# A change to a kernel

A Trainium2 kernel in raw Bass. Each change is traced through the code before it is run; then its result is given, and at the end why.

## The inputs

The reference program's inputs, by name, type and shape:

~~~text
x: float32 [16, 256, 128]
ctx_1024: float32 [16, 64, 128]
fside_BxSxS2_0: float32 [16, 256, 64]
mask_BxS2_ik0: int32 [16, 64]
mask_1x1xSxS2_ik0: int32 [1, 1, 256, 64]
mask_SxS2_bk1: bool [256, 64]
mask_BxS2_bf0: bool [16, 64]
g_xattn: float32 [4]
g_ffn: float32 [4]
L0_xattn_Wq_w: float32 [128, 128]
L0_xattn_Wq_b: float32 [128]
L0_xattn_Wk_w: float32 [128, 128]
L0_xattn_Wk_b: float32 [128]
L0_xattn_Wv_w: float32 [128, 128]
L0_xattn_Wv_b: float32 [128]
L0_xattn_Wo_w: float32 [128, 128]
L0_xattn_Wo_b: float32 [128]
L0_ffn_gate_w: float32 [8, 128]
L0_ffn_W1: float32 [8, 128, 512]
L0_ffn_b1: float32 [8, 512]
L0_ffn_W2: float32 [8, 512, 128]
L0_ffn_b2: float32 [8, 128]
L0_ffn_sW1: float32 [128, 512]
L0_ffn_sb1: float32 [512]
L0_ffn_sW2: float32 [512, 128]
L0_ffn_sb2: float32 [128]
L1_xattn_w_q: float32 [128, 128]
L1_xattn_b_q: float32 [128]
L1_xattn_w_k: float32 [128, 128]
L1_xattn_b_k: float32 [128]
L1_xattn_w_v: float32 [128, 128]
L1_xattn_b_v: float32 [128]
L1_xattn_w_o: float32 [128, 128]
L1_xattn_b_o: float32 [128]
L1_ffn_weight: float32 [128, 128]
L2_xattn_Wq: float32 [128, 128]
L2_xattn_bq: float32 [128]
L2_xattn_Wk: float32 [128, 128]
L2_xattn_bk: float32 [128]
L2_xattn_Wv: float32 [128, 128]
L2_xattn_bv: float32 [128]
L2_xattn_Wo: float32 [128, 128]
L2_xattn_bo: float32 [128]
L2_ffn_w_gate: float32 [128, 16]
L2_ffn_w_noise: float32 [128, 16]
L2_ffn_W1: float32 [16, 128, 256]
L2_ffn_b1: float32 [16, 256]
L2_ffn_W2: float32 [16, 256, 128]
L2_ffn_b2: float32 [16, 128]
L3_xattn_Wq: float32 [128, 128]
L3_xattn_bq: float32 [128]
L3_xattn_Wk: float32 [128, 128]
L3_xattn_bk: float32 [128]
L3_xattn_Wv: float32 [128, 128]
L3_xattn_bv: float32 [128]
L3_xattn_Wo: float32 [128, 128]
L3_xattn_bo: float32 [128]
L3_ffn_switch_w: float32 [128, 8]
L3_ffn_switch_b: float32 [8]
L3_ffn_w1: float32 [8, 128, 512]
L3_ffn_b1: float32 [8, 512]
L3_ffn_w2: float32 [8, 512, 128]
L3_ffn_b2: float32 [8, 128]
~~~

## The kernel

This version passes the check below. Parts that the changes do not touch are left out, as marked.

~~~python
from contextlib import ExitStack
import numpy as np
import concourse.bass as bass
from concourse import mybir
ALU = mybir.AluOpType
ACT = mybir.ActivationFunctionType
AXX = mybir.AxisListType.X
AXXY = mybir.AxisListType.XY
F32 = mybir.dt.float32
I32 = mybir.dt.int32
U32 = mybir.dt.uint32
U8 = mybir.dt.uint8
P = 128
B, S, SK, D = 16, 256, 64, 128
NH, DK = 16, 8
NT = B * S // P
CH = 4
NC = NT // CH
CT = CH * P
QT = S // P
GH = 4
NG = NH // GH
NP = NH // 2
LAYERS = 4
E0, F0 = 8, 512
CHOICES = (2, 1)
HT = NT // 2
HALF = tuple(c * HT + E0 - 1 for c in CHOICES)
GROUPS = tuple(2 * -(-tiles // CH) for tiles in HALF)
ROWS = max(GROUPS) // 2 * CT
# ... lines 31 to 40 left out
NV = 2 * DK + 2
VW = B * NP * NV
NS = 6
RT3 = 5 * HT * E0 + 2 * (HT // 2 + HT) * E0
# ... lines 45 to 48 left out
        self.sem, self.base = sem, base
# ... lines 50 to 68 left out
def build(nc, ins, out, sorted_x, sorted_y, sorted_z, token_y):
    ctx = ExitStack()
    with ctx:
# ... lines 72 to 75 left out
        def sem(name):
            return ctx.enter_context(nc.semaphore(name))
# ... lines 78 to 122 left out
        xrows = sb("xrows", [P, NT, D])
# ... lines 124 to 145 left out
        pen1, pkp = (xrows[:, k * NT // 4:(k + 1) * NT // 4, :].rearrange("p t d -> p (t d)").rearrange("p (b k) -> p b k", b=B) for k in range(2))
        fetched = xrows
# ... lines 148 to 158 left out
        rows = sb("rows", [P, NT * 2], I32)
# ... lines 160 to 170 left out
        fourT = xrows[:].rearrange("p t d -> p (t d)").rearrange("p (s k n) -> p s k n", s=2, k=4)
# ... lines 172 to 174 left out
        rows_high = xrows[:].rearrange("p t d -> p (t d)")[:, 0:(NC - LOW) * CH * ZW].rearrange("p (t d) -> p t d", d=ZW)
# ... lines 176 to 178 left out
        rt3 = [ctxz[:, h * RT3:h * RT3 + 5 * HT * E0].rearrange("p (k t e) -> p k t e", k=5, e=E0) for h in range(2)]
        upto3 = [ctxz[:, h * RT3 + 5 * HT * E0:(h + 1) * RT3].rearrange("p (k t e) -> p k t e", k=2, e=E0) for h in range(2)]
        ended3 = [ctxz[0:1, h * RT3 + 5 * HT * E0:h * RT3 + 5 * HT * E0 + HALF[1] * E0].rearrange("p (n e) -> p n e", e=E0) for h in range(2)]
        on = vraw[:].rearrange("p s d -> p (s d)")
        onT = attnT[:].rearrange("p s d -> p (s d)")
        rc = sb("rc", [P, NH, 2])
        lna = sb("lna", [P, 2, CH, 2])
        lnd = sb("lnd", [P, 2, CH])
        lnr = sb("lnr", [P, 2, CH])
        lnb = sb("lnb", [P, 2, CH])
        lna0 = sb("lna0", [P, NC // 2, CH, 2])
        lnd0, lnr0, lnb0, lnh0 = (sb(name, [P, NC // 2, CH]) for name in ("lnd0", "lnr0", "lnb0", "lnh0"))
        lnh = sb("lnh", [P, 2, CH])
        bvs = rden[:].rearrange("p s k -> p (s k)")
        psS = pb("psS", (P, NG, 512))
        psT = pb("psT")
        psM = pb("psM")
        psO = pb("psO", (P, 2, 512))
        psV, psB, psY = psO[:, 0, :], psO[:, 1, :], psM[:]
        moe_out = [psO, psS[:, 2:4, :]]
        ld = {n: sem("ld_" + n) for n in "x0 x1 first att0 ctx const attw mask ffn0 ffn1 ffn2 ffn3 gate zero blank".split()}
        def stages(prefix, steps, n):
            sems = {k: sem(f"{prefix}_{k}") for k in steps}
            return [{k: Count(sems[k], per_stage * before) for k, per_stage in steps.items()} for before in range(n)]
        ln = stages("ln", LN_STEPS, len(LN_PLACE))
        LN = {n: Stage(**ln[k]) for n, k in LN_PLACE.items()}
        AT = [Stage(**stages("att", ATT_STEPS, 1)[0])]
        FF = [Stage(**stages(f"ffn{n}", dict.fromkeys(names.split(), 0), 1)[0])
              for n, names in enumerate((FFN_NAMES, "", "", FFN_NAMES))]
        s_stat = sem("stats")
        s_rn = sem("rstd_steps")
        s_setup = sem("setup")
        s_pen = sem("penalties")
        s_tg = sem("tanh_gates")
        s_vz = sem("vblk_preset")
        s_bv = sem("value_bias_spread")
        s_add, s_max, s_shift = sem("biased"), sem("row_max"), sem("shifted")
        s_t, s_pT, s_pv = sem("probs_turned"), sem("probs_turned_kept"), sem("values_weighted")
        s_oT, s_oN, s_rc, s_on = sem("sums_kept"), sem("outputs_turned"), sem("sums_inverted"), sem("outputs_scaled")
        s_ont, s_onT, s_y, s_res = sem("heads_turned"), sem("heads_kept"), sem("projected"), sem("attention_added")
        s_qp, s_qT, s_s, s_kv = sem("queries"), sem("queries_kept"), sem("scores"), sem("keys_values_kept")
        s_first, s_part, s_bn1, s_bnq, s_bnf = sem("first_inverse_stds"), sem("half_chunks_combined"), sem("stats_after_experts"), sem("stats_for_queries"), sem("stats_for_ffn")
        s_lnp, s_xn = sem("norm_steps"), sem("normed")
        s_xq, s_xf = sem("normed_for_queries_kept"), sem("normed_for_ffn_kept")
        s_rstd = sem("inverse_stds")
        s_b0, s_bs = sem("first_bias_added"), sem("shared_bias_added")
        s_bx, s_b2 = sem("attention_bias_added"), sem("expert_bias_added")
        s_full, s_free = sem("shared_bank_filled"), sem("shared_bank_read")
        s_up, s_relu = sem("four_up"), sem("four_relu")
        s_one = sem("value_ones_preset")
        s_four = sem("four_setup")
        s_rt = [sem("route0")]
        s_lg = [sem("logits0")]
        s_gates = [sem("gates0"), sem("gates3")]
# ... lines 233 to 240 stand in the diff
        s_tw = sem("ternary_steps")
        s_ws = sem("ternary_sum")
        s_out = sem("out")
        block = ctx.enter_context(nc.Block())
        def tile_of(b, qt):
            return b * QT + qt
        def group_size(r, g):
            n = GROUPS[r] // 2
            return HALF[r] - (n - 1) * CH if g % n == n - 1 else CH
        def first_tile(r, g):
            n = GROUPS[r] // 2
            return g // n * HALF[r] + g % n * CH
        SINGLE = GROUPS[1] - 2
        def outputs_before(g):
            return min(g, SINGLE) + sum(group_size(1, k) for k in range(SINGLE, g))
        def moe_sync(sp_):
            q, n = FF[0], GROUPS[0] // 2
            def load(h, g, s, first):
                if not first:
                    sp_.wait_ge(*q.xgt(h * n + g - 1))
                sp_.dma_start(xg[:, s].rearrange("p (t d) -> p t d", t=CH), sorted_x[h][bass.ds(g * CT, CT), :].rearrange("(t p) d -> p t d", p=P)).then_inc(s_xl[0][s], 16)
            def store(h, g, s, size=CH):
# ... lines 263 to 269 stand in the diff
                    for s in range(2):
                        store(0, n - 2 + s, s, group_size(0, n - 2 + s))
                with sp_.Fori(1, n // 2) as i:
                    for s in range(2):
                        load(h, i * 2 + s, s, False)
                        store(h, i * 2 + s - 2, s)
            for s in range(2):
                store(1, n - 2 + s, s, group_size(0, n - 2 + s))
        def scattered(slot, g):
            return 16 * sum(group_size(1, k) for k in range(slot, g, YS))
        def last_moe_sync(sp_):
            q, n = FF[3], GROUPS[1] // 2
            def load(g):
                if g > 1:
                    sp_.wait_ge(*q.xgt(g - 1))
                sp_.dma_start(xg[:, g % 2].rearrange("p (t d) -> p t d", t=CH),
                              sorted_z[g // n][g % n * CT:(g % n + 1) * CT, 0:D].rearrange("(t p) d -> p t d", p=P)).then_inc(s_xl[1][g % 2], 16)
            def tokens_of(h):
                sp_.dma_start(ids[:, h, :], sorted_z[h][0:HALF[1] * P, D:D + 1].bitcast(I32).rearrange("(t p) o -> p (t o)", p=P), allow_slow_non_contiguous=True).then_inc(s_ids[h], 16)
            def outputs_of(h):
                for k in range(YS):
                    sp_.wait_ge(s_ys[k], scattered(k, (h + 1) * n))
                for cc in range(NC // 2):
                    sp_.dma_start(fetched[:, h * HT + cc * CH:h * HT + (cc + 1) * CH, :],
                                  token_y[h][cc * CT:(cc + 1) * CT, :].rearrange("(t p) d -> p t d", p=P)).then_inc(s_yl[cc], 16)
            for h in range(2):
                sp_.wait_ge(s_sc[1][h], HT * 16)
                load(h * n)
                load(h * n + 1)
                tokens_of(h)
                for g in range(2, n):
                    load(h * n + g)
                    if h and g == 3:
                        outputs_of(0)
            outputs_of(1)
        @block.sync
        def _(sp_):
            sp_.dma_start(ident[:], ins["ident"]).then_inc(ld["first"], 16)
            for h in range(2):
                sp_.dma_start(x[:, h * HT:(h + 1) * HT, :], ins["x"][h * HT * P:(h + 1) * HT * P].rearrange("(t p) d -> p t d", p=P)).then_inc(ld[f"x{h}"], 16)
            sp_.dma_start(wat[:, 0], ins["wat"][0].rearrange("w i o -> i w o")).then_inc(ld["att0"], 16)
            sp_.dma_start(hmask[:], ins["hmask"]).then_inc(ld["first"], 16)
            sp_.dma_start(bqk[:], ins["bqk"]).then_inc(ld["att0"], 16)
            sp_.wait_ge(s_setup, 2)
            for h in range(2):
                sp_.dma_start(bvh[64 * h:64 * h + 64, h * D // 2:(h + 1) * D // 2],
                              ins["bv"][h].partition_broadcast(P // 2)).then_inc(ld["att0"], 16)
            sp_.dma_start(bo0[:], ins["bo"][0].partition_broadcast(P)).then_inc(ld["att0"], 16)
            sp_.dma_start(bo[:], ins["bo"].partition_broadcast(1)).then_inc(ld["att0"], 16)
# ... lines 319 to 349 left out
            with sp_.Fori(0, ROWS // CT) as g:
                for h in range(2):
                    sp_.dma_start(sorted_x[h][bass.ds(g * CT, CT), :].rearrange("(t p) d -> p t d", p=P), zeros.rearrange("p (t d) -> p t d", t=CH)).then_inc(ld["zero"], 16)
# ... lines 353 to 365 left out
        def statistics(n, tile, count):
            for t in range(count):
                nc.vector.bn_stats(st[:, bass.ds(tile + t, 1), :], x[:, bass.ds(tile + t, 1), :]).then_inc(s_bn1 if n == 2 else s_stat, 1)
        def ln_vector(dve, n):
            q = LN[n]
            if n == 0:
                for h in range(2):
                    dve.wait_ge(ld[f"x{h}"], 16)
                    statistics(0, h * HT, HT)
# ... lines 375 to 396 left out
            for c in range(NC):
                for t in range(c * CH, c * CH + CH - 1):
                    op = nc.vector.tensor_scalar(xrows[:, t, :], x[:, t, :], mean[:, t:t + 1], y[:, t:t + 1], ALU.subtract, ALU.mult)
                op.then_inc(q.xn.sem, 1)
        def first_norm_scalar(act, evac_queries):
            q = LN[0]
            def normalise(c):
                t = c * CH + CH - 1
                nc.scalar.activation(xrows[:, t, :], x[:, t, :], ACT.Identity, bias=vr[:, 2, t:t + 1], scale=vr[:, 1, t:t + 1]).then_inc(q.xa.sem, 1)
# ... lines 406 to 421 left out
        def first_norm_tensor(pe, queries, scores):
            q = LN[0]
            def chunk(c):
# ... lines 425 to 428 left out
                for t in range(CH):
                    mm = nc.tensor.transpose(psO[:, c % 2, t * P:(t + 1) * P], xrows[:, c * CH + t, :], ident[:])
# ... lines 431 to 457 left out
        def normalise_chunk(act, c):
            act.wait_ge(s_dev, c + 1)
            for t in range(CH):
                op = nc.scalar.activation(xrows[:, c * CH + t, :], x[:, c * CH + t, :], ACT.Identity, bias=lnb[:, c % 2, t:t + 1], scale=lnr[:, c % 2, t:t + 1])
            op.then_inc(s_nr, 1)
        def turn_chunk(pe, c):
# ... lines 464 to 466 left out
            for t in range(CH):
                mm = nc.tensor.transpose(psT[:, t * P:(t + 1) * P], xrows[:, c * CH + t, :], ident[:])
# ... lines 469 to 479 left out
        def att_tensor(pe, l):
            q = AT[l]
            def queries(b):
                nc.tensor.matmul(psM[:, 0:S], wat[:, l, 0, :], xnT[:, bass.ds(b * S, S)], start=True, stop=True).then_inc(q.qp.sem, 1)
            def keys_values(b, s):
                nc.tensor.matmul(psM[:, S:S + SK], wat[:, l, 1, :], ctxz[:, bass.ds(b * 2 * SK + SK, SK)], start=True, stop=True)
                for h in range(2):
                    at = S + SK + h * D // 2
                    mm = nc.tensor.matmul(psM[:, at:at + D // 2], ctxz[:, b * 2 * SK + (1 - h) * SK:b * 2 * SK + (3 - h) * SK],
                                          wat[:, l, 2, h * D // 2:(h + 1) * D // 2], start=True, stop=True)
                mm.then_inc(q.kv.sem, 1)
            def keep_clock(bank, count):
                for _ in range(count):
# ... lines 493 to 618 left out
        def att_vector(dve, l):
# ... lines 620 to 634 left out
            def sum_rows(u, j, early):
# ... lines 636 to 639 left out
                rows = sp[:, j, :].rearrange("p (e k a) -> p k e a", e=2, a=NP)
                nc.vector.tensor_reduce(rd, rows, AXXY, ALU.add).then_inc(q.esum.sem, 1)
                dve.wait_ge(*q.esum(u + 1))
                nc.vector.reciprocal(rd, rd).then_inc(q.erec.sem, 1)
            def residual(u, qt, k):
# ... lines 645 to 647 left out
                xt = x[:, bass.ds(u, 1), :].rearrange("p a d -> p (a d)")
# ... lines 649 to 733 left out
        def route_vector(dve, added):
# ... lines 735 to 743 left out
            choices = [oh1, oh2][:CHOICES[r]]
# ... lines 745 to 761 left out
            h, g = HT // 2, E0 // 2
# ... lines 763 to 768 left out
            for d in (1, 2, 4, 8):
                step(nc.vector.tensor_tensor(upto[:, 1 - src, :, h:], upto[:, src, :, h:], upto[:, src, :, h - d:h + HT - d], ALU.add))
                src = 1 - src
            total = upto[:, src, :, h + HT - 1, :]
            many = tmp.rearrange("p t e -> p (t e)").rearrange("p (h e k) -> p h e k", h=2, e=E0)
            step(nc.vector.tensor_tensor(many, total.rearrange("p h e -> p h e ()").broadcast_to([P, 2, E0, HT]),
                                         first_row[:, 0:HT].rearrange("p (a c k) -> p a c k", a=1, c=1).broadcast_to([P, 2, E0, HT]), ALU.is_gt))
# ... lines 776 to 781 left out
            step(nc.vector.tensor_tensor(cnt4, ps[:, 0], upto[:, src, :, h - 1:h + HT - 1], ALU.add))
            for half in range(2):
                step(nc.vector.scalar_tensor_tensor(cnt4[:, half], tsum[:, st_, half, g - 1:g + E0 - 1].rearrange("p e -> p () e").broadcast_to([P, HT, E0]),
                                                    float(P), cnt4[:, half], ALU.mult, ALU.add))
            for k, oh in enumerate(choices):
                step(nc.vector.tensor_tensor(tmp, cnt, oh, ALU.mult))
                step(nc.vector.tensor_reduce(idx, tmp, AXX, ALU.add))
                step(nc.vector.tensor_copy(rows[:, 0:NT * CHOICES[r]].rearrange("p (t c) -> p t c", c=CHOICES[r])[:, :, k], idx))
# ... lines 790 to 827 left out
        def route_parts(dve, h):
# ... lines 829 to 834 left out
            m, sm, idx = (rs[:, k, h * HT:(h + 1) * HT] for k in range(3))
            upto, ended, ts = upto3[h], ended3[h], tsum[:, :, h]
            hh, g, src = HT // 2, E0 // 2, 0
            ps = psB[:, 0:2 * HT * E0].rearrange("p (w t e) -> p w t e", w=2, e=E0)
            def over(v):
                return v.rearrange("p (t e) -> p t e", e=1).broadcast_to([P, HT, E0])
            iota = iota8[:, :].rearrange("p (t e) -> p t e", t=1).broadcast_to([P, HT, E0])
# ... lines 842 to 849 left out
            def rank():
# ... lines 851 to 855 left out
                for d in (1, 2, 4, 8):
                    step(nc.vector.tensor_tensor(upto[:, 1 - src, hh:], upto[:, src, hh:], upto[:, src, hh - d:hh + HT - d], ALU.add))
                    src = 1 - src
                nc.vector.tensor_tensor(cnt, ps[:, 0], upto[:, src, hh - 1:hh + HT - 1], ALU.add).then_inc(s_free, 1)
                many = tmp.rearrange("p t e -> p (t e)").rearrange("p (e k) -> p e k", e=E0)
                step(nc.vector.tensor_tensor(many, upto[:, src, hh + HT - 1, :].rearrange("p e -> p e ()").broadcast_to([P, E0, HT]),
                                             first_row[:, 0:HT].rearrange("p k -> p () k").broadcast_to([P, E0, HT]), ALU.is_gt))
                step(nc.vector.tensor_reduce(ts[:, 0, g:], many, AXX, ALU.add))
            def place_rows():
# ... lines 865 to 869 left out
                step(nc.vector.scalar_tensor_tensor(cnt, ts[:, st_, g - 1:g + E0 - 1].rearrange("p e -> p () e").broadcast_to([P, HT, E0]),
# ... lines 871 to 873 left out
                step(nc.vector.tensor_copy(rows[:, h * HT:(h + 1) * HT], idx))
# ... lines 875 to 883 left out
            def gates():
# ... lines 885 to 887 left out
                step(nc.vector.tensor_scalar(pw[:, 0, h * HT:(h + 1) * HT], sm, tg[:, LAYERS + 3:LAYERS + 4], None, ALU.mult))
# ... lines 889 to 950 left out
        def moe_tensor(pe, r, norm_of_last=None, logits_of_last=None, ranks_of_second=None):
            q, nf = FF[3 * r], F0 // P
            def transpose_group(g):
                pe.wait_ge(s_xl[r][g % 2], (g // 2 + 1) * 16)
# ... lines 955 to 974 left out
                mm.then_inc(q.y.sem, 1)
            if r == 0:
                pe.wait_ge(s_rt[r], ROWS_AT[r])
                pe.wait_ge(*q.x(NC))
            transpose_group(0)
            last = None
            for g in range(GROUPS[r]):
                pe.wait_ge(*q.xgT(g + 1))
                for t in range(group_size(r, g)):
                    j = first_tile(r, g) + t
                    up(j, g % 2, t)
                    if last:
                        down(*last)
                    last = (j, g % 2, t)
                    if t == 0 and g > 1 and not (r and g >= SINGLE):
                        pe.wait_ge(*q.ye(g - 1))
                    if t == 1 and g + 1 < GROUPS[r]:
                        transpose_group(g + 1)
                    if r and j == 0:
                        norm_of_last(pe)
                    if r and j == 1:
                        logits_of_last(pe)
                    if r and j == RANK_TILE:
                        ranks_of_second(pe)
            down(*last)
        def moe_scalar(act, r, keep_last=None):
            q, nf = FF[3 * r], F0 // P
            func = ACT.Gelu if r == 0 else ACT.Gelu_apprx_tanh
            def evac_group(g):
                act.wait_ge(*q.xgt(g + 1))
                if g > 1:
                    act.wait_ge(*q.up(first_tile(r, g - 1)))
                nc.scalar.activation(xgT[:, g % 2, 0:group_size(r, g) * P], psT[:, 0:group_size(r, g) * P], ACT.Copy).then_inc(q.xgT.sem, 1)
            def gelu(j):
                act.wait_ge(*q.up(j + 1))
                if j > 1:
                    act.wait_ge(*q.y(j - 1))
                for f in range(nf):
                    op = nc.scalar.activation(hs[:, j % 2, f, :], psS[:, j % 2, f * P:(f + 1) * P], func, bias=b1copy[:, j % 4, f:f + 1])
                op.then_inc(q.act.sem, 1)
            evac_group(0)
            for g in range(GROUPS[r]):
                for t in range(group_size(r, g)):
                    gelu(first_tile(r, g) + t)
                    if r and g == t == 0:
                        keep_last(act)
                    if t == 1 and g + 1 < GROUPS[r]:
                        evac_group(g + 1)
# ... lines 1023 to 1029 stand in the diff
                for t in range(CH):
                    xt = x[:, bass.ds(c * CH + t, 1), :].rearrange("p a d -> p (a d)")
                    y = fetched[:, (cc * CH + t) * nch + n, :] if nch == 2 else fetched[:, c * CH + t, :]
                    op = nc.vector.scalar_tensor_tensor(xt, y, pw[:, n, bass.ds(c * CH + t, 1)], xt, ALU.mult, ALU.add)
                op.then_inc(q.x.sem if n == nch - 1 else q.ix.sem, 1)
            if r == 0:
                dve.wait_ge(*q.x(NC + c + 1))
                statistics(2, c * CH, CH)
        def combine_last(dve, h, cc):
            dve.wait_ge(s_yl[cc], (h + 1) * 16)
            for t in range(h * HT + cc * CH, h * HT + (cc + 1) * CH):
                op = nc.vector.scalar_tensor_tensor(x[:, t, :], fetched[:, t, :], pw[:, 0, t:t + 1], x[:, t, :], ALU.mult, ALU.add)
            op.then_inc(FF[3].x.sem, 1)
        def moe_vector(dve, r, take_last=None, choose_second=None, rank_second=None, place_second=None, second_gates=None):
            l, nch = 3 * r, CHOICES[r]
            q = FF[l]
            def copy_weights(j):
                g = next(k for k in range(GROUPS[r]) if j < first_tile(r, k) + group_size(r, k))
                s, t = g % 2, j - first_tile(r, g)
                e = dve.value_load(expert[0:1, bass.ds(j, 1)], min_val=0, max_val=E0 - 1)
                if j > 3:
                    dve.wait_ge(*q.y(j - 3))
                if t == 0 and g > 1:
                    dve.wait_ge(*q.ye(outputs_before(g - 1) if r else g - 1))
                nc.vector.tensor_copy(wcopy[:, j % 4, 0].rearrange("p f n -> p (f n)"), w1[:, bass.ds(e, 1), :].rearrange("p a n -> p (a n)"))
                nc.vector.tensor_copy(b1copy[:, j % 4, :], b1[:, r, bass.ds(e, 1), :].rearrange("p a n -> p (a n)"))
                nc.vector.tensor_copy(b2copy[:, s, t, :], b2[:, bass.ds(e, 1), :].rearrange("p a n -> p (a n)"))
                nc.vector.tensor_copy(wcopy[:, j % 4, 1], w2[:, bass.ds(e, 1), :, :].rearrange("p a f n -> p (a f) n")).then_inc(q.copied.sem, 1)
            def output_of_one(g, t):
                n = group_size(1, g)
                dve.wait_ge(*q.y(first_tile(1, g) + t + 1))
                if t == 0:
                    dve.wait_ge(*q.copied(first_tile(1, g) + n))
                    dve.wait_ge(s_ys[g % YS], scattered(g % YS, g))
                nc.vector.tensor_tensor(yslots[g % YS][:, t * P:(t + 1) * P], moe_out[1][:, (first_tile(1, g) + t) % 2, t * P:(t + 1) * P], b2copy[:, g % 2, t, :], ALU.add).then_inc(q.ye.sem, 1)
            def outputs(g):
                s, n = g % 2, group_size(r, g)
                dve.wait_ge(*q.y(first_tile(r, g) + n))
                dve.wait_ge(*q.copied(first_tile(r, g) + n))
                if r:
                    if g >= YS:
                        dve.wait_ge(s_ys[g % YS], scattered(g % YS, g))
                    nc.vector.tensor_tensor(yslots[g % YS][:, 0:n * P], moe_out[r][:, s, 0:n * P], b2copy[:, s, 0:n].rearrange("p t d -> p (t d)"), ALU.add).then_inc(q.ye.sem, 1)
                    return
                if g > 1:
                    dve.wait_ge(s_st[r][s], g // 2 * 16)
                nc.vector.tensor_tensor(yb[:, s, 0:n * P], moe_out[r][:, s, 0:n * P], b2copy[:, s, 0:n].rearrange("p t d -> p (t d)"), ALU.add).then_inc(q.ye.sem, 1)
            if r:
                dve.wait_ge(ld["ffn3"], (2 * E0 + 1) * 16)
# ... lines 1079 to 1083 left out
            ahead = 4 if r else 3
            for j in range(ahead):
                copy_weights(j)
            if r:
                take_last()
                choose_second()
            n = GROUPS[r]
            m = n - (2 if r == 0 else 0) - NC // 2
            for g in range(n):
                if m <= g < m + NC // 2:
                    if r == 0 and g == m:
                        gates_vector(dve)
                    if r:
                        combine_last(dve, 0, g - m)
                    else:
                        combine(dve, 0, 0, g - m)
                if r and g >= SINGLE:
                    for t in range(group_size(r, g)):
                        for j in range(ahead, min(first_tile(r, g) + t + 4, 2 * HALF[r])):
                            copy_weights(j)
                            ahead = j + 1
                        output_of_one(g, t)
                    continue
                for j in range(ahead, min(first_tile(r, g) + group_size(r, g) + 3, 2 * HALF[r])):
                    copy_weights(j)
                    if r and j == PLACE_TILE:
                        place_second()
                    ahead = j + 1
                outputs(g)
                if r and g == 0:
                    rank_second()
            if r:
                second_gates()
                for cc in range(NC // 2):
                    combine_last(dve, 1, cc)
        def penalties(pool):
            pool.wait_ge(ld["mask"], 5 * 16)
            nc.gpsimd.tensor_scalar(pen1, mk1, 0.0, NEG, ALU.is_equal, ALU.mult).then_inc(s_pen, 1)
            nc.gpsimd.tensor_scalar(bias2[:], mk2[:], 0.0, NEG, ALU.is_equal, ALU.mult).then_inc(s_pen, 1)
            nc.gpsimd.tensor_scalar(pen3[:], mk3[:], NEG, None, ALU.mult).then_inc(s_pen, 1)
            nc.gpsimd.tensor_scalar(pkp, kp3[:], NEG, None, ALU.mult).then_inc(s_pen, 1)
            pool.wait_ge(s_pen, 4)
            for qt in range(QT):
                nc.gpsimd.tensor_tensor(bias1[:, :, qt, :], bias1[:, :, qt, :], pen1, ALU.add).then_inc(s_pen, 1)
                nc.gpsimd.tensor_tensor(bias3[:, :, qt, :], pkp, pen3[:, qt, :].rearrange("p (a k) -> p a k", a=1).broadcast_to([P, B, SK]),
                                        ALU.add).then_inc(s_pen, 1)
            pool.wait_ge(s_pen, 8)
        def fetch(pool, r, c, part):
# ... lines 1132 to 1143 stand in the diff
            for cc in chunks:
                fetch(pool, r, h * (NC // 2) + cc, range(CH * CHOICES[r]))
        def moe_gpsimd(pool, r):
            spread_chunk(pool, NC - 1)
            pool.wait_ge(ld["ffn0"], (2 * (E0 + 1) + 1) * 16)
            nc.gpsimd.tensor_tensor(bs0[:], b2[:, E0, :], tg[:, LAYERS:LAYERS + 1].broadcast_to([P, D]), ALU.mult).then_inc(s_bs, 1)
            pool.wait_ge(s_bs, 1)
            for c in range(NC):
                pool.wait_ge(s_nr, c + 1)
                xc = x[:, c * CH:(c + 1) * CH, :]
                nc.gpsimd.tensor_tensor(xc, xc, bs0[:].rearrange("p (t d) -> p t d", t=1).broadcast_to([P, CH, D]), ALU.add).then_inc(s_bs, 1)
            pool.wait_ge(s_rt[r], ROWS_AT[r])
            pool.wait_ge(ld["zero"], 2 * ROWS // CT * 16)
            pool.wait_ge(ld["blank"], 3 * 16)
# ... lines 1158 to 1166 stand in the diff
            pool.wait_ge(s_half[h], RANKED)
            pool.wait_ge(s_token, 2)
            for t in tiles:
                k = h * HT + t
                row = rows_low[:, k, :] if k < LOW * CH else rows_high[:, k - LOW * CH, :]
                nc.gpsimd.indirect_dma_start(sorted_z[h], bass.IndirectOffsetOnAxis(rows[:, k:k + 1], 0), row, None).then_inc(s_sc[1][h], 16)
        def last_experts_gpsimd(pool):
            q, n = FF[3], GROUPS[1] // 2
            def scatter_outputs(g):
                if g % n == 0:
                    pool.wait_ge(s_ids[g // n], 16)
                for t in range(group_size(1, g)):
                    pool.wait_ge(*q.ye(outputs_before(g) + (t + 1 if g >= SINGLE else 1)))
                    nc.gpsimd.indirect_dma_start(token_y[g // n], bass.IndirectOffsetOnAxis(ids[:, g // n, g % n * CH + t:g % n * CH + t + 1], 0),
                                                 yslots[g % YS][:, t * P:(t + 1) * P], None).then_inc(s_ys[g % YS], 16)
            scatter_outputs(0)
            scatter_rows(pool, 1, range(HT))
            for g in range(1, 2 * n):
                scatter_outputs(g)
        def ternary_sum(dve):
            dve.wait_ge(ld["ffn1"], 16)
            nc.vector.tensor_reduce(wab[:, 0:1], wq4[:], AXX, ALU.add, apply_absolute_value=True).then_inc(s_tw, 1)
        def tern_prepare_vector(dve):
            dve.wait_ge(s_ws, 1)
            nc.vector.tensor_scalar(wab[:, 1:2], psM[:, 0:1], EPS, None, ALU.max).then_inc(s_tw, 1)
            dve.wait_ge(s_tw, 2)
            nc.vector.reciprocal(wab[:, 2:3], wab[:, 1:2]).then_inc(s_tw, 1)
            dve.wait_ge(s_tw, 3)
            nc.vector.tensor_scalar(wtn[:, 0], wq4[:], wab[:, 2:3], None, ALU.mult).then_inc(s_tw, 1)
            dve.wait_ge(s_tw, 4)
            nc.vector.tensor_scalar(wtn[:, 1], wtn[:, 0], 0.5, None, ALU.is_gt).then_inc(s_tw, 1)
            nc.vector.tensor_scalar(wtn[:, 0], wtn[:, 0], -0.5, None, ALU.is_lt).then_inc(s_tw, 1)
            dve.wait_ge(s_tw, 6)
            nc.vector.tensor_tensor(wtn[:, 0], wtn[:, 1], wtn[:, 0], ALU.subtract).then_inc(s_tw, 1)
            dve.wait_ge(s_tw, 7)
            nc.vector.tensor_scalar(wq4[:], wtn[:, 0], wab[:, 1:2], None, ALU.mult).then_inc(s_tw, 1)
        def setup_tensor(pe):
            pe.wait_ge(s_tw, 1)
            for l in range(1, LAYERS):
                at = psM[:, l * D:(l + 1) * D]
                nc.tensor.matmul(at, bvc[:, l - 1:l].broadcast_to([P, P]), wat[:, l, 3, :], start=True, stop=False)
                nc.tensor.matmul(at, ones1[:, :], bo[:, l, :], start=False, stop=True)
            nc.tensor.matmul(psM[:, 0:1], mmean[:, :], wab[:, 0:1], start=True, stop=True).then_inc(s_ws, 1)
        def setup_vector(dve):
            for l in range(1, LAYERS):
                nc.vector.tensor_scalar(bx[:, l - 1, :], psM[:, l * D:(l + 1) * D], tg[:, l:l + 1], None, ALU.mult).then_inc(s_four, 1)
                nc.vector.tensor_scalar(bkm[:, l - 1, :], hmask[:, :, 0], bqk[:, l, 1:2], None, ALU.mult).then_inc(s_four, 1)
            nc.vector.tensor_copy(ctx3[:, 2::2], ctx3[:, 1::2]).then_inc(s_four, 1)
# ... lines 1215 to 1217 left out
            at = 2 * (LAYERS - 1) + 1
            nc.vector.tensor_scalar(gc2[:, :], tg[:, LAYERS + 2:LAYERS + 3].broadcast_to([P, E2]), low * top, None, ALU.mult).then_inc(s_four, 1)
            dve.wait_ge(s_four, at + 1)
            nc.vector.tensor_scalar(gc2[:, 1:2], tg[:, LAYERS + 2:LAYERS + 3], top, None, ALU.mult).then_inc(s_four, 1)
            dve.wait_ge(s_four, at + 2)
# ... lines 1223 to 1225 left out
            for e in range(1, E2):
                dve.wait_ge(s_four, at + 2 + E2 + e)
# ... lines 1228 to 1306 left out
        for n in range(FIRST, FINAL):
            both = [(kind, c) for kind, c in (("query", query_norm(n)), ("ffn", ffn_norm(n))) if c is not None]
            for use in both:
                place[use] = sorted(c % NC for _, c in both).index(use[1] % NC)
        def vals(l, b, p):
            at = (b * NP + p) * NV
            return valsZ[l][:, at:at + 32]
# ... lines 1314 to 1322 left out
        def stream_tensor(pe):
# ... lines 1324 to 1346 left out
            def ranks(h):
# ... lines 1348 to 1350 left out
                nc.tensor.matmul(psB[:, 0:HT * E0], tri[:, :], oh, start=True, stop=True)
                nc.tensor.matmul(psB[:, HT * E0:2 * HT * E0], onesm[:, :], oh, start=True, stop=True).then_inc(s_full, 1)
# ... lines 1353 to 1380 left out
            def weigh_values(u):
# ... lines 1382 to 1388 left out
                for half in range(2):
                    for r in range(4):
                        p = 4 * half + r
                        at = (QT * qt + half) * P
                        mm = nc.tensor.matmul(psV[32 * r:32 * r + 32, at:at + P], vals(layer(n), n % B, p), pT[:, qt, p, :],
# ... lines 1394 to 1490 left out
        def stream_scalar(act):
# ... lines 1492 to 1497 left out
            def keep_values(l, g):
                act.wait_ge(s_full, turn["values", l, g] + 1)
                at = valsZ[l][:, 0:VW].rearrange("p (b a c) -> p b a c", b=B, c=NV)[:, g * 4:(g + 1) * 4]
                for e in range(2):
                    op = nc.scalar.activation(at[:, :, :, e * DK:(e + 1) * DK], psB.rearrange("p (b e a d) -> p e b a d", b=4, e=2, d=DK)[:, e],
# ... lines 1503 to 1577 left out
                    keep_probs(2 * n + 1, 1)
                if query_norm(n) is not None:
                    normalise(("query", query_norm(n)))
                if quick(normalise_ffn(n)):
                    normalise(("ffn", normalise_ffn(n)))
                if n == NB + 2:
                    gates_scalar(act, 0)
            def keep_last(act):
                keep_normed(("ffn", 3 * NC - 1))
            return keep_last
        def stream_vector(dve):
            def add_bias(u):
                n, qt = divmod(u, QT)
                l, b = layer(n), n % B
                dve.wait_ge(s_s, n + 1)
                if u >= NS:
                    dve.wait_ge(s_t, 2 * (u - NS) + 2)
                bias = bias2[:, qt, :] if l == 2 else (bias1 if l == 1 else bias3)[:, b, qt, :]
                nc.vector.tensor_tensor(ring[:, u % NS, :].rearrange("p (g h k) -> p g h k", g=NG, h=GH),
                                        psS[:, :, qt * 256:(qt + 1) * 256].rearrange("p g (h k) -> p g h k", h=GH),
                                        bias.rearrange("p k -> p () () k").broadcast_to([P, NG, GH, SK]), ALU.add).then_inc(s_add, 1)
            def row_max(u):
                dve.wait_ge(s_add, u + 1)
                if u > 3:
                    dve.wait_ge(s_shift, u - 3)
                nc.vector.tensor_reduce(mx[:, u % 4, 0:NH], ring[:, u % NS, :].rearrange("p (h k) -> p h k", k=SK), AXX, ALU.max).then_inc(s_max, 1)
            def scale_outputs(n):
                dve.wait_ge(s_oN, n + 1)
                groups = psV.rearrange("p (a c) -> p a c", c=32)
                nc.vector.reciprocal(rc[:, :, :], groups[:, :, 2 * DK:NV]).then_inc(s_rc, 1)
                dve.wait_ge(s_rc, n + 1)
                if n:
                    dve.wait_ge(s_ont, n)
                nc.vector.tensor_tensor(on.rearrange("p (a e d) -> p a e d", e=2, d=DK), groups[:, :, 0:2 * DK].rearrange("p a (e d) -> p a e d", e=2),
                                        rc[:, :, :].rearrange("p a e -> p a e ()").broadcast_to([P, NH, 2, DK]), ALU.mult).then_inc(s_on, 1)
            def add_attention(n):
                l, b = layer(n), n % B
                dve.wait_ge(s_y, n + 1)
                dve.wait_ge(s_bx, n // 2 + 1)
                xt = x[:, QT * b:QT * b + QT, :].rearrange("p a d -> p (a d)")
                nc.vector.scalar_tensor_tensor(xt, psY[:, 0:S], tg[:, l:l + 1], xt, ALU.mult, ALU.add).then_inc(s_res, 1)
                dve.wait_ge(s_res, n + 1)
                for t in range(QT * b, QT * b + QT):
                    nc.vector.bn_stats(st[:, t, :], x[:, t, :]).then_inc(s_bnf, 1)
            def take_logits(c):
                use, t = turn["logits", c], c % (NC // 2) * CH
                dve.wait_ge(s_full, use + 1)
                nc.vector.tensor_tensor(rt3[(c - 2 * NC) // (NC // 2)][:, 0, t:t + CH, :], psB[:, 0:CH * E0].rearrange("p (t e) -> p t e", e=E0),
# ... lines 1626 to 1632 stand in the diff
                    for t in tiles:
                        op = nc.vector.scalar_tensor_tensor(x[:, t, :], fetched[:, (t - NT // 2) * CHOICES[0] + i, :], pw[:, i, t:t + 1], x[:, t, :], ALU.mult, ALU.add)
                    op.then_inc(s_part, 1)
                dve.wait_ge(s_part, 2 * k + 2)
                for t in tiles:
                    nc.vector.bn_stats(st[:, t, :], x[:, t, :]).then_inc(s_bn1, 1)
            def query_stats(c):
                for t in range(CH * c, CH * c + CH):
                    nc.vector.bn_stats(st[:, t, :], x[:, t, :]).then_inc(s_bnq, 1)
            def add_ternary(c):
                use = turn["ternary", c]
                dve.wait_ge(s_full, use + 1)
                xt = x[:, CH * c:CH * c + CH, :].rearrange("p a d -> p (a d)")
                nc.vector.scalar_tensor_tensor(xt, psB, tg[:, LAYERS + 1:LAYERS + 2], xt, ALU.mult, ALU.add).then_inc(s_free, 1)
                dve.wait_ge(s_free, use + 1)
                query_stats(c)
            def add_four(i):
                use, c = turn["down", i], i // 2
                dve.wait_ge(s_full, use + 1)
                dve.wait_ge(s_b2, c + 1)
                xt = x[:, CH * c:CH * c + CH, :].rearrange("p a d -> p (a d)")
                nc.vector.tensor_tensor(xt, psB, xt, ALU.add).then_inc(s_free, 1)
                if i % 2:
                    dve.wait_ge(s_free, use + 1)
                    query_stats(c)
            dve.wait_ge(*FF[0].ye(GROUPS[0]))
            for keep in (valsA, valsB):
                nc.vector.memset(keep[:, VW:VW + 32 - NV], 0.0)
                nc.vector.tensor_copy(keep[:, 0:VW].rearrange("p (a c) -> p a c", c=NV)[:, :, 2 * DK:NV],
                                      sel[:, :].rearrange("p e -> p () e").broadcast_to([P, B * NP, 2])).then_inc(s_one, 1)
            dve.wait_ge(s_pen, 8)
            choose, rank, place_rows, gates = route_parts(dve, 0)
            for n in range(FIRST, NB + 4):
                if 0 <= 2 * (n + AHEAD) - 2 < NU:
                    add_bias(2 * (n + AHEAD) - 2)
                    add_bias(2 * (n + AHEAD) - 1)
                    row_max(2 * (n + AHEAD) - 2)
                if 0 <= 2 * (n + AHEAD) - 1 < NU:
                    row_max(2 * (n + AHEAD) - 1)
                if logits_at(n) is not None and not quick(logits_at(n)):
                    take_logits(logits_at(n))
                if 0 <= n - 1 < NB:
                    scale_outputs(n - 1)
                if ternary_at(n) is not None:
                    add_ternary(ternary_at(n))
                if down_at(n) is not None:
                    add_four(down_at(n))
                if quick(logits_at(n)):
# ... lines 1681 to 1700 left out
        def stream_gpsimd(pool):
# ... lines 1702 to 1719 left out
            for n in range(FIRST, FINAL):
# ... lines 1721 to 1738 left out
                for c, m in fetch_at(n):
                    fetch(pool, 0, c, range(m, m + 1))
# ... lines 1741 to 1743 left out
        def _(pe):
# ... lines 1745 to 1753 left out
        def _(act):
# ... lines 1755 to 1764 left out
        def _(dve):
# ... lines 1766 to 1795 left out
        def _(pool):
# ... lines 1797 to 1804 left out
def kernel(**inputs):
# ... lines 1806 to 1819 left out
    blank[:, D] = (HT * P + np.arange(ROWS3)).astype(np.int32).view(np.float32)
    data = {
# ... lines 1822 to 1826 left out
        "wat": np.stack([np.stack([by_half(T(a[w.format(n)])) if n == "v" or n in "qk" and l == 0 else T(a[w.format(n)]) for n in "qkvo"]) for l, (w, _) in enumerate(att)]),
        "bqk": np.ascontiguousarray(np.stack([np.stack([a[b.format(n)] if l else by_half(a[b.format(n)]) for n in "qk"]) for l, (_, b) in enumerate(att)]).transpose(2, 0, 1)),
        "bv": by_half(a[att[0][1].format("v")]).reshape(2, D // 2),
        "bvc": np.ascontiguousarray(np.stack([a[b.format("v")] for _, b in att[1:]]).T),
        "bo": np.stack([a[b.format("o")] for _, b in att]),
# ... lines 1832 to 1850 left out
        "token": (np.arange(P)[:, None] + P * (np.arange(NT)[None, :] % HT)).astype(np.int32),
# ... lines 1852 to 1861 left out
    sorted_x, sorted_y = ([nc.dram_tensor(f"{name}{half}", (rows, D), F32, kind="Internal").ap() for half in range(2)] for name, rows in (("sorted_x", ROWS), ("sorted_y", max(HALF) * P)))
    sorted_z = [nc.dram_tensor(f"sorted_z{half}", (ROWS3, ZW), F32, kind="Internal").ap() for half in range(2)]
    token_y = [nc.dram_tensor(f"token_y{half}", (HT * P + ROWS3, D), F32, kind="Internal").ap() for half in range(2)]
    build(nc, ins, out, sorted_x, sorted_y, sorted_z, token_y)
    r = run_bass_kernel_spmd(nc, [{k + "_dram": v for k, v in data.items()}], core_ids=[0])
    return r.results[0]["out_dram"].reshape(B, S, D)
~~~

## The check

Each version is built for the chip and then run in the instruction-level simulator with its race detector on. The run must end, and the outputs must be finite and agree with the reference within bounds. A version can fail by a data race, a semaphore race, a deadlock, NaN or inf, wrong values, a read of memory that it has not written, or a refusal by the build. The simulator fills memory that was never written with NaN and refuses most reads of bytes that still belong to an earlier tile.

## Change 1, to the kernel above

~~~diff
--- before.py
+++ after.py
@@ -233,8 +233,10 @@
         s_half = [sem("route3_half0"), sem("route3_half1")]
         s_rank = [sem("ranks0")]
         s_cnt = [sem("one_hots0")]
-        s_sc, s_xl, s_st, s_ga = ([[sem(f"{name}{r}_{s}") for s in range(2)] for r in range(2)]
-                                  for name in ("scatter", "sorted_load", "sorted_store", "fetch"))
+        s_sc, s_xl, s_st = ([[sem(f"{name}{r}_{s}") for s in range(2)] for r in range(2)]
+                             for name in ("scatter", "sorted_load", "sorted_store"))
+        s_spread = [[sem(f"scatter0_half{h}_{lane}") for lane in range(2)] for h in range(2)]
+        s_fetch = [[sem(f"fetch0_{s}_{lane}") for lane in range(2)] for s in range(2)]
         s_dev, s_nr, s_nt, s_nk = sem("ffn0_deviations"), sem("ffn0_normed"), sem("ffn0_turned"), sem("ffn0_kept")
         s_token, s_ids = sem("tokens_set"), [sem(f"sorted_tokens_loaded{h}") for h in range(2)]
         s_ys, s_yl = [sem(f"outputs_scattered{k}") for k in range(YS)], [sem(f"outputs_loaded{k}") for k in range(NC // 2)]
@@ -263,7 +265,8 @@
                 sp_.wait_ge(*q.ye(h * n + g + 1))
                 sp_.dma_start(sorted_y[h][bass.ds(g * CT, size * P), :].rearrange("(t p) d -> p t d", p=P), yb[:, s, 0:size * P].rearrange("p (t d) -> p t d", t=size)).then_inc(s_st[0][s], 16)
             for h in range(2):
-                sp_.wait_ge(s_sc[0][h], CHOICES[0] * HT * 16)
+                for lane in range(2):
+                    sp_.wait_ge(s_spread[h][lane], HT * 16)
                 for s in range(2):
                     load(h, s, s, h == 0)
                 if h:
@@ -1023,7 +1026,8 @@
         def combine(dve, r, h, cc):
             q, nch = FF[3 * r], CHOICES[r]
             c = h * (NC // 2) + cc
-            dve.wait_ge(s_ga[r][cc % 2], (h * (NC // 4) + cc // 2 + 1) * nch * CH * 16)
+            for lane in range(2):
+                dve.wait_ge(s_fetch[cc % 2][lane], (h * (NC // 4) + cc // 2 + 1) * CH * 16)
             for n in range(nch):
                 if n:
                     dve.wait_ge(*q.ix(c + 1))
@@ -1132,12 +1136,16 @@
             nch = CHOICES[r]
             nt, s, k = CH * nch, c % 2, c // 2
             if k and part[0] == 0:
-                pool.wait_ge(s_ga[r][s], k * nt * 16)
+                for lane in range(2):
+                    pool.wait_ge(s_fetch[s][lane], k * CH * 16)
             if r == 0 and c >= NC // 2 and part[0] == 0:
                 pool.wait_ge(*FF[0].x(NC + c - NC // 2 + 1))
             at = c * nt % NT
             for m in part:
-                nc.gpsimd.indirect_dma_start(fetched[:, at + m, :], None, sorted_y[c // (NC // 2)], bass.IndirectOffsetOnAxis(rows[:, c * nt + m:c * nt + m + 1], 0)).then_inc(s_ga[r][s], 16)
+                lane = m % 2
+                if c < NC // 2 and m > 1:
+                    pool.wait_ge(s_fetch[s][lane], (k * CH + m // 2) * 16)
+                nc.gpsimd.indirect_dma_start(fetched[:, at + m, :], None, sorted_y[c // (NC // 2)], bass.IndirectOffsetOnAxis(rows[:, c * nt + m:c * nt + m + 1], 0)).then_inc(s_fetch[s][lane], 16)
         def fetch_half(pool, r, h, chunks):
             for s in range(2):
                 pool.wait_ge(s_st[r][s], (h + 1) * GROUPS[r] // 4 * 16)
@@ -1158,9 +1166,12 @@
             for t in range(NT):
                 for m in range(CHOICES[0]):
                     at = t * CHOICES[0] + m
-                    nc.gpsimd.indirect_dma_start(sorted_x[t // HT], bass.IndirectOffsetOnAxis(rows[:, at:at + 1], 0), xrows[:, t, :], None).then_inc(s_sc[0][t // HT], 16)
+                    if t % HT:
+                        pool.wait_ge(s_spread[t // HT][m], t % HT * 16)
+                    nc.gpsimd.indirect_dma_start(sorted_x[t // HT], bass.IndirectOffsetOnAxis(rows[:, at:at + 1], 0), xrows[:, t, :], None).then_inc(s_spread[t // HT][m], 16)
             for h in range(2):
-                pool.wait_ge(s_sc[0][h], CHOICES[0] * HT * 16)
+                for lane in range(2):
+                    pool.wait_ge(s_spread[h][lane], HT * 16)
             penalties(pool)
             fetch_half(pool, r, 0, range(NC // 2))
         def scatter_rows(pool, h, tiles):
@@ -1626,7 +1637,8 @@
                                         swb[:, :].rearrange("p e -> p () e").broadcast_to([P, CH, E0]), ALU.add).then_inc(s_free, 1)
             def combine_part(k):
                 cc, tiles = k // 2, range(NT // 2 + 2 * k, NT // 2 + 2 * k + 2)
-                dve.wait_ge(s_ga[0][cc % 2], (NC // 4 + cc // 2 + 1) * CHOICES[0] * CH * 16)
+                for lane in range(2):
+                    dve.wait_ge(s_fetch[cc % 2][lane], (NC // 4 + cc // 2 + 1) * CH * 16)
                 for i in range(CHOICES[0]):
                     if i:
                         dve.wait_ge(s_part, 2 * k + 1)
~~~

### Trace

1. The diff, in order.
   - Semaphore list: `s_ga` goes (four semaphores); `s_spread[h][lane]` and `s_fetch[s][lane]` come (eight). `s_sc`, `s_xl`, `s_st` stay.
   - `moe_sync`: the wait on `s_sc[0][h]` becomes two waits on `s_spread[h][lane]` at `HT * 16`.
   - `combine`: the wait on `s_ga` becomes two on `s_fetch[cc % 2][lane]`.
   - `fetch`: the chunk wait is split by lane, a wait is added inside a chunk for `c < NC // 2 and m > 1`, and the increment moves to the lane.
   - `moe_gpsimd`: scatters gain a wait `t % HT * 16` on their own lane; the closing wait is split.
   - `combine_part`: the same split as `combine`.
   No tile, bank, shape or address changes.

2. Constants. B·S/P = 16·256/128 gives NT = 32; CH = 4, NC = 8, HT = 16, `CHOICES[0]` = 2, GH and the rest untouched. A half therefore has 16 tiles, two scatters each: 32 scatters, formerly waited for as 2·16·16 = 512.

3. The scatters. Each is `...xrows[:, t, :], None).then_inc(s_spread[t // HT][m], 16)`. For half 0, lane 0 takes m = 0 and lane 1 takes m = 1, 16 increments of 16 each, so 256 per lane; `HT * 16` = 256. Does the added wait ask for something not yet issued?
   - t = 0: no wait, both lanes issued.
   - t = 1, m = 0: waits for 16 on lane 0; one scatter issued there. Reachable, and the total issued so far.
   - t = 9: waits for 144; nine issued on that lane.
   - t = 15: waits for 240; fifteen issued.
   - t = 16: `t % HT` is 0, no wait, but the semaphores are those of half 1 and start at 0.
   - t = 31: waits for 240 on `s_spread[1][m]`; fifteen issued.
   Every wait equals all the increments issued to that semaphore, so only one set of increments can meet it. The Trainium skill's DMA page warns that two DMAs in flight sharing a semaphore can satisfy an intermediate threshold early; here at most one per lane is in flight, which removes that case.

4. Can these waits block for ever? The pool queue waits on its own earlier DMAs, whose sources (`xrows`, `rows`) are ready before the first one: `pool.wait_ge(s_rt[r], ROWS_AT[r])`, the zero and blank waits stand in front. A DMA engine waits for no semaphore once issued, as the DMA page states, so each scatter finishes without further pool work. No cycle.

5. Readers of the scattered rows. `moe_sync` waits for both lanes at 256 before `load(h, s, s, h == 0)` reads `sorted_x[h]`. The sum of the two is the old 512, each semaphore complete. Would one lane alone have sufficed? Not lane 0 alone, whose last scatter is issued before lane 1's, and the loop covers `range(2)`. Closed. The pool then waits for all four before `penalties`, which writes `pen1` and `pkp` inside `xrows`, the scatters' source. The order of reads against that overwrite holds: 256 on each lane means all 32 scatters of each half are done.

6. The fetches of the first half, c = 0..3, called as `fetch(pool, r, h * (NC // 2) + cc, range(CH * CHOICES[r]))`, so m = 0..7, nt = 8. Lane = m % 2, four increments per lane and chunk, 64.
   - c = 0 (s = 0, k = 0): m = 0, 1 issue freely. m = 2 waits lane 0 for (0 + 1)·16 = 16, one issued. m = 3 waits lane 1 for 16. m = 6: 48, three issued. m = 7: 48 on lane 1, three issued.
   - c = 1: s = 1, other semaphores, same numbers.
   - c = 2 (s = 0, k = 1): `part[0] == 0`, waits both lanes for 1·4·16 = 64, all that c = 0 posted. m = 2: (4 + 1)·16 = 80, five issued on lane 0. m = 7: (4 + 3)·16 = 112, seven issued.
   - c = 3: the same on s = 1.
   Each threshold is again the full count issued on that lane.

7. The second half: c = 4 through `fetch_half(pool, 0, 1, range(1))`, c = 5..7 through `fetch(pool, 0, c, range(m, m + 1))`. The inner wait is off. For c = 4, m = 0: k = 2, waits both lanes of s = 0 for 128, which c = 0 and c = 2 posted. Then up to four DMAs per lane are in flight on one semaphore. Is any intermediate value waited for? The only thresholds on these semaphores are multiples of 64: 192 after c = 4, awaited at c = 6 (k = 3, 3·4·16 = 192), and 256 after c = 6. Each is the whole count issued when met, because c = 6 is not begun before 192 is reached. `fetch_at` is left out, so the order m = 0..7 within a chunk cannot be seen; its calls are not altered.

8. `combine(dve, 0, 0, cc)`: threshold (0 + cc // 2 + 1)·4·16. cc = 0: 64 on both lanes of s = 0; cc = 3: 128 on both lanes of s = 1. These equal chunks k + 1 on the slot. Could a later chunk's increments meet the 64? Chunk c = 2 is issued only after the pool itself saw 64 on both lanes, so 64 is reached by c = 0 alone. Overwriting `fetched` at c = 4 still waits for `FF[0].x(NC + c - NC // 2 + 1)`; that line is untouched.

9. `combine_part(k)`: k = 0, cc = 0: (2 + 0 + 1)·4·16 = 192 on s = 0, met by c = 4 complete. k = 7, cc = 3: (2 + 1 + 1)·64 = 256 on s = 1, met by c = 7. Slot agreement: c = cc + 4, so c % 2 = cc % 2. Fits.

10. Do the pool's new waits close a cycle with other engines? During c = 0..3 the pool only waits on its own gathers; these read `sorted_y`, whose stores are waited for by `s_st` in `fetch_half` beforehand. The vector engine's `combine` waits on the pool, and the pool does not wait for the vector engine while it fetches c = 0..3. No cycle.

11. Names and resources. `s_ga` no longer exists; every printed use was rewritten, and printed calls to `fetch` and `combine` pass r = 0, so the lost index r costs nothing. `s_sc[1]` remains for `scatter_rows`. `s_sc[0]` has no increment any more; no printed wait remains on it. Lines left out could hold another use; none is visible. Semaphores grow by four; the printed names give roughly a hundred beside the stage lists, against the 256 on the core, of which some are reserved, though the full total cannot be formed.

12. Weighing. The riskiest new access is `load` of `sorted_x[h]` and the `penalties` overwrite of `xrows`, both closed by the two-lane waits at 256. Lane counts match in both halves, and the added waits only order more. The forecast is that the version passes, with the remaining risk in unseen uses of the removed names.

Verdict before the run: it passes the check (chance of passing: 88 in 100).

### Result

The version passed the check. It also gave the right result on a Trainium2 chip.

## Why change 1 passed

A near version failed with a semaphore race:

~~~text
SemaphoreRace: Pool (I-17705) waits for semaphore $217 scatter0_0 >= 16, which can be met by Pool (I-17699) (incremented it to 16) and also by Pool (I-17702) (incremented it to 32): on hardware the wait may pass after either.
~~~

From that version to this one (the hunks that bear on the fault; 3 others are left out):

~~~diff
--- before.py
+++ after.py
@@ -234,6 +234,8 @@
         s_rank = [sem("ranks0")]
         s_cnt = [sem("one_hots0")]
-        s_sc, s_xl, s_st, s_ga = ([[sem(f"{name}{r}_{s}") for s in range(2)] for r in range(2)]
-                                  for name in ("scatter", "sorted_load", "sorted_store", "fetch"))
+        s_sc, s_xl, s_st = ([[sem(f"{name}{r}_{s}") for s in range(2)] for r in range(2)]
+                             for name in ("scatter", "sorted_load", "sorted_store"))
+        s_spread = [[sem(f"scatter0_half{h}_{lane}") for lane in range(2)] for h in range(2)]
+        s_fetch = [[sem(f"fetch0_{s}_{lane}") for lane in range(2)] for s in range(2)]
         s_dev, s_nr, s_nt, s_nk = sem("ffn0_deviations"), sem("ffn0_normed"), sem("ffn0_turned"), sem("ffn0_kept")
         s_token, s_ids = sem("tokens_set"), [sem(f"sorted_tokens_loaded{h}") for h in range(2)]
@@ -1133,12 +1137,14 @@
             nt, s, k = CH * nch, c % 2, c // 2
             if k and part[0] == 0:
-                pool.wait_ge(s_ga[r][s], k * nt * 16)
+                for lane in range(2):
+                    pool.wait_ge(s_fetch[s][lane], k * CH * 16)
             if r == 0 and c >= NC // 2 and part[0] == 0:
                 pool.wait_ge(*FF[0].x(NC + c - NC // 2 + 1))
             at = c * nt % NT
             for m in part:
-                if r == 0 and c < NC // 2 and m > 1:
-                    pool.wait_ge(s_ga[r][s], (k * nt + m - 1) * 16)
-                nc.gpsimd.indirect_dma_start(fetched[:, at + m, :], None, sorted_y[c // (NC // 2)], bass.IndirectOffsetOnAxis(rows[:, c * nt + m:c * nt + m + 1], 0)).then_inc(s_ga[r][s], 16)
+                lane = m % 2
+                if c < NC // 2 and m > 1:
+                    pool.wait_ge(s_fetch[s][lane], (k * CH + m // 2) * 16)
+                nc.gpsimd.indirect_dma_start(fetched[:, at + m, :], None, sorted_y[c // (NC // 2)], bass.IndirectOffsetOnAxis(rows[:, c * nt + m:c * nt + m + 1], 0)).then_inc(s_fetch[s][lane], 16)
         def fetch_half(pool, r, h, chunks):
             for s in range(2):
@@ -1161,10 +1167,10 @@
                 for m in range(CHOICES[0]):
                     at = t * CHOICES[0] + m
-                    landed = at % (CHOICES[0] * HT) - 1
-                    if landed > 0:
-                        pool.wait_ge(s_sc[0][t // HT], landed * 16)
-                    nc.gpsimd.indirect_dma_start(sorted_x[t // HT], bass.IndirectOffsetOnAxis(rows[:, at:at + 1], 0), xrows[:, t, :], None).then_inc(s_sc[0][t // HT], 16)
+                    if t % HT:
+                        pool.wait_ge(s_spread[t // HT][m], t % HT * 16)
+                    nc.gpsimd.indirect_dma_start(sorted_x[t // HT], bass.IndirectOffsetOnAxis(rows[:, at:at + 1], 0), xrows[:, t, :], None).then_inc(s_spread[t // HT][m], 16)
             for h in range(2):
-                pool.wait_ge(s_sc[0][h], CHOICES[0] * HT * 16)
+                for lane in range(2):
+                    pool.wait_ge(s_spread[h][lane], HT * 16)
             penalties(pool)
             fetch_half(pool, r, 0, range(NC // 2))
~~~

The riskiest place is the new wait inside the scatter loop: a partial count on a semaphore still being incremented. Here it is `pool.wait_ge(s_spread[t // HT][m], t % HT * 16)`, and each lane receives one scatter per `t`. At `t` = 1, `m` = 0 it asks for 16 with one scatter issued on that lane; at `t` = 15 it asks for 240 with fifteen issued. Every threshold is the whole count issued, so only one set of increments can meet it.

The near version kept one semaphore per half with `landed = at % (CHOICES[0] * HT) - 1`. At `at` = 2 it waited for 16 with two scatters issued. The message names that semaphore, `scatter0_0 >= 16`, and two Pool increments, to 16 and to 32; `I-17699` and `I-17702` are likely the scatters for `at` = 0 and 1.

The rule comes from the message, and the Trainium skill's DMA page states its chip side: two DMAs in flight on one semaphore can fill a count before the earlier has landed.

The near version's `(k * nt + m - 1) * 16` in `fetch` has the same shape: at `c` = 0, `m` = 2 it asks for 16 with two issued. That race was not run. `(k * CH + m // 2) * 16` on its own lane closes it.

The trace in hindsight. The forecast was right. Step 3 decided it, counting each scatter threshold against the issues on its own lane; step 6 did the same for the fetches.

Step 7 is false in "The only thresholds on these semaphores are multiples of 64": chunks `c` < 4 also wait for 16, 32, 48, 80, 96 and 112, as step 6 partly lists. Multiples of 64 holds for the waits met from `c` = 4 onward, so the conclusion stands.

Step 7 left `fetch_at` unseen, and step 11 left unseen uses of the removed names and the full semaphore total open. The pass settles these for the build and the simulator; the chip run gave the right result.

To carry over. When waits are added inside a loop of DMAs, check that each increment a wait does not count is ordered after the wait or after the increments it counts; a window of two unordered DMAs in flight that is waited for by a partial count needs two semaphores.
